# A change to a kernel

A Trainium2 kernel in raw Bass for eight cores. Each change is traced through the code before it is run; then its result is given, and at the end why.

## The inputs

From the reference program:

~~~python
kernel_name = 'mk_macaron_d1_jaxref_4096_70c49c'
~~~

The reference program's inputs, by name, type and shape, before any split over the cores:

~~~text
L0_attn_x: float32 [2, 4096, 4096]
L0_attn_Wq: float32 [4096, 4096]
L0_attn_Wk: float32 [128, 4096]
L0_attn_Wv: float32 [128, 4096]
L0_attn_Wo: float32 [4096, 4096]
L0_ffn_W_base: float32 [4096, 4096]
L0_ffn_b_base: float32 [4096]
L0_ffn_W_router: float32 [8, 4096]
L0_ffn_A: float32 [8, 16, 4096]
L0_ffn_B: float32 [8, 4096, 16]
~~~

## The kernel

This version passes the check below. Parts that the changes do not touch are left out, as marked.

~~~python
import numpy as np
import concourse.bass as bass
import concourse.mybir as mybir
from concourse.bass_utils import run_bass_kernel_spmd
from contextlib import ExitStack
F32 = mybir.dt.float32
BF16 = mybir.dt.bfloat16
AX = mybir.AxisListType
ALU = mybir.AluOpType
ACT = mybir.ActivationFunctionType
D = 4096
NC = 32
H = 32
DH = 128
OWN = 1024
EXT = 1536
NKC = EXT // 128
# ... lines 18 to 20 left out
PE, ACE, DVE, POOL, SP = "tensor", "scalar", "vector", "gpsimd", "sync"
ENGS = (SP, POOL, ACE, DVE, PE)
class Prog:
    def __init__(self):
        self.ops = {e: [] for e in ENGS}
        self.cnt = {e: 0 for e in ENGS}
    def emit(self, e, fn, waits=(), inc=True):
        self.ops[e].append((fn, tuple(t for t in waits if t is not None), e if inc else None, 1))
        if inc:
            self.cnt[e] += 1
        return (e, self.cnt[e])
    def dma(self, e, sem, out, in_, waits=()):
        self.cnt.setdefault(sem, 0)
        self.cnt[sem] += 16
        self.ops[e].append((lambda q, o=out, i=in_: q.dma_start(out=o, in_=i),
                            tuple(t for t in waits if t is not None), sem, 16))
        return (sem, self.cnt[sem])
    def drain(self, e=DVE):
        self.ops[e].append((lambda v: v.drain(), (), None, 0))
    def now(self, e):
        return (e, self.cnt[e]) if self.cnt[e] else None
def resh(ap, shape):
    names = [chr(97 + i) for i in range(len(shape))]
    return ap.rearrange("p (" + " ".join(names) + ") -> p " + " ".join(names),
                        **{n: s for n, s in zip(names, shape)})
class Region:
    def __init__(self, t, off, words):
        self.t, self.off, self.end = t, off, off + words
    def f32(self, words, shape=None):
        o = self.off
        self.off += words
        assert self.off <= self.end, (self.off, self.end)
        ap = self.t[:, o:o + words]
        return resh(ap, shape) if shape else ap
    def bf16(self, n, shape=None):
        ap = self.f32((n + 1) // 2).bitcast(BF16)
        return resh(ap, shape) if shape else ap
# ... lines 58 to 62 left out
    def again(self):
        return Region(self.t, self.off, self.end - self.off)
def build():
    nc = bass.Bass("TRN2", target_bir_lowering=False, dynamic_dma_scratch_size=2048)
    dt = lambda n, s, d=F32, k="ExternalInput": nc.dram_tensor(n, s, d, kind=k).ap()
    xp_h = dt("xp", [12, 128, NC * 128])
    xr_h = dt("xr", [3, NC, 128, 512])
    wb_h = dt("wb", [NC, 128, D])
    wq_h = dt("wq", [NC, 128, D])
# ... lines 72 to 75 left out
    wr_h = dt("wr", [128, NC * 8])
    bs_h = dt("bs", [128, D])
    bb_h = dt("bb", [128, NC])
    cos_h = dt("cosx", [3, 128, 512])
    sin_h = dt("sinx", [3, 128, 512])
    a01_h = dt("a01", [128, 16])
    vm_h = dt("vm", [128, NKC])
    eye_h = dt("eye", [128, 128])
    out_h = dt("out", [2, NC, 128, 512], F32, "ExternalOutput")
    x1h = dt("x1h", [3, NC, 128, 512], F32, "Internal")
    x2h = dt("x2h", [2, NC, 128, 512], F32, "Internal")
    ctx = ExitStack()
    E = ctx.enter_context
    arena = E(nc.sbuf_tensor("arena", [128, AW], F32))
    PS = E(nc.psum_tensor("PS", [128, 4096], F32))
    bank = lambda b: PS[:, b * 512:(b + 1) * 512]
    bankh = lambda b: PS[:, b * 512:(b + 1) * 512].bitcast(BF16)
    pr = Prog()
    root = Region(arena, 0, AW)
    cst = root.sub(1488)
    XCR = [root.sub(8192) for _ in range(3)]
# ... lines 97 to 100 left out
    xc = [r.again().bf16(NC * 512, (NC, 512)) for r in XCR]
# ... lines 102 to 104 left out
    idb = cst.bf16(128)
    onesb = cst.bf16(128)
    onesf = cst.f32(128)
    one1 = cst.f32(1)
    eps1 = cst.f32(1)
    eps4 = cst.f32(1)
    bh = cst.f32(NC)
    vmf = cst.f32(NKC)
    vmb = cst.bf16(NKC)
    a01 = cst.f32(16)
    eyef = cst.f32(128)
    rst = cst.f32(NC * 8)
    ltm = cst.f32(32, (4, 8))
    eq1 = cst.f32(32, (4, 8))
    eq2 = cst.f32(32, (4, 8))
    msk = cst.f32(32, (4, 8))
    m1 = cst.f32(4)
    m2 = cst.f32(4)
    dm = cst.f32(4)
    p1 = cst.f32(4)
    p2 = cst.f32(4)
    rcol = cst.f32(4)
    hwt = cst.bf16(512)
    msb = [cst.f32(128) for _ in range(2)]
    o1 = OR.again()
# ... lines 130 to 143 stand in the diff
    f1["rh"] = rhr.again().f32(1536)
    tabh = [rhr.f32(512) for _ in range(2)]
# ... lines 146 to 152 stand in the diff
    OT = OR.again().bf16(2 * H * 512, (2, H, 512))
    ring2 = [OR.again().f32(8192)[:, k * 512:(k + 1) * 512] for k in range(16)]
    x1r = XCR[1].again()
    f2 = dict(ar=x1r.bf16(NC * 136, (NC, 136)), bb=x1r.bf16(D),
              xs=[x1r.f32(512) for _ in range(4)], tmp=[x1r.f32(512) for _ in range(2)],
              hw=x1r.bf16(OWN))
    kv2 = KVR.again()
    f2.update(acc1=kv2.f32(1024), acc2=kv2.f32(1024), sqs=[kv2.f32(512) for _ in range(2)],
              rh=kv2.f32(1024))
    kvr = KVR.again()
    krb = kvr.bf16(EXT)
    vext = kvr.bf16(NKC * 130, (NKC, 130))
    tab = [[kvr.f32(512) for _ in range(2)] for _ in range(2)]
    att = XCR[2].again()
    sgb = [att.bf16(3072) for _ in range(2)]
# ... lines 168 to 192 stand in the diff
    def load_half(src, dst, tile=None, hf=0):
        k = stg_n[0] % 2
        stg_n[0] += 1
        assert all(q[0] != k for q in stg_q)
        stg_q.append((k, pr.dma(SP, "stg%d" % k, stg[k], src, [stg_free[k]]), dst, tile, hf))
    def cast_half(extra=None, parts=1):
        k, g, dst, tile, hf = stg_q.pop(0)
        ws = [g, extra]
        if tile is not None and tile >= 3 and hf == 0:
            free = wt_done[tile - 3].get("end")
            assert free is not None, tile
            ws.append(free)
        s3 = resh(stg[k], (16, 128))
# ... lines 206 to 210 left out
        stg_free[k] = c
        if tile is not None:
            wt_done[tile]["tok"][hf] = c
        return c
    def stage(src, dst, extra=None, parts=1):
        load_half(src, dst)
        return cast_half(extra, parts)
    wt_n = [0]
    wt_done = {}
    def wload(src, half=None, k=None):
        if half in (None, 0):
            k = wt_n[0]
            wt_n[0] += 1
            wt_done[k] = {"tok": [None, None]}
        w = wring[k % 3]
        for hf in ((0, 1) if half is None else (half,)):
            load_half(src[:, hf * 2048:(hf + 1) * 2048], w[:, hf * 16:(hf + 1) * 16, :], k, hf)
        return k
# ... lines 229 to 231 left out
    def wtile(src, parts=1, half=None, k=None):
        k = wload(src, half, k)
        for _ in ((0, 1) if half is None else (half,)):
            cast_half(None, parts)
        return k
    g_n = [0]
    bank_free = {}
    def kpart(wk, rhs_t, rdy=(), stop=False, chunks=range(NC), g=None, per=None):
        w = wring[wk % 3]
        tk = wt_done[wk]["tok"]
        if g is None:
            g = g_n[0]
            g_n[0] += 1
        b = g % 4
        tok = None
        for n, c in enumerate(chunks):
            ws = []
            if n == 0:
                ws = [tk[0], bank_free.get(b)] + list(rdy)
            if c == 16:
                ws = ws + [tk[1]]
            fin = (n == len(chunks) - 1)
            tok = pr.emit(PE, lambda t, c=c, b=b, w=w, n=n, fin=fin, r=rhs_t: t.matmul(
                bank(b), w[:, c, :], r[:, c, :], start=(n == 0), stop=(fin and stop)), ws, fin)
            if per is not None:
                per(n)
        return g, tok
    ar_free = [None, None]
    def aphase_piece(f, xct, p, rdy, lo=None):
        b = 4 + p // 2
        o = (p % 2) * 256
        tok = None
        for c in range(NC):
            ws = list(rdy) + [ar_free[p // 2]] if c == 0 else []
            tok = pr.emit(PE, lambda t, c=c, b=b, o=o, p=p: t.matmul(
                bank(b)[:, o:o + 136], xct[:, c, p * 128:(p + 1) * 128], f["ar"][:, c, :],
                start=(c == 0), stop=(c == NC - 1)), ws, c == NC - 1)
        return tok
    gt = {"d": None, "a": None, "pe": None}
    def rcolumn(f, t, r_tok, b6_free):
        rh = f["rh"][:, t * 512:(t + 1) * 512]
        tok = None
        for p in range(4):
            tok = pr.emit(PE, lambda q, p=p: q.matmul(
                bank(6)[:, p:p + 1], rh[0:1, p * 128:(p + 1) * 128], one1[0:1, 0:1],
                start=True, stop=True), [r_tok, b6_free, c_set] if p == 0 else [], p == 3)
        return pr.emit(ACE, lambda a: a.activation(rcol, bank(6)[:, 0:4], ACT.Copy), [tok, gt["d"]])
    def gating(f, t, a_tok, rc):
        arv = resh(PS[:, 4 * 512:6 * 512], (4, 256))
        pr.emit(DVE, lambda v: v.tensor_copy(ltm, arv[:, :, 128:136]), [a_tok])
        pr.drain()
        pr.emit(DVE, lambda v: v.reduce_max(m1, ltm, axis=AX.X))
        pr.drain()
        b8 = lambda x: x.unsqueeze(2).broadcast_to([128, 4, 8])
        pr.emit(DVE, lambda v: v.tensor_tensor(eq1, ltm, b8(m1), ALU.is_equal))
        pr.drain()
        pr.emit(DVE, lambda v: v.scalar_tensor_tensor(msk, eq1, -1e30, ltm, ALU.mult, ALU.add))
        pr.drain()
        pr.emit(DVE, lambda v: v.reduce_max(m2, msk, axis=AX.X))
        pr.drain()
        pr.emit(DVE, lambda v: v.tensor_tensor(eq2, msk, b8(m2), ALU.is_equal))
        pr.emit(DVE, lambda v: v.tensor_tensor(dm, m1, m2, ALU.subtract))
# ... lines 294 to 300 stand in the diff
        pr.emit(DVE, lambda v: v.tensor_tensor(eq1, eq1, eq2, ALU.add))
        pr.drain()
        h4 = resh(hwt, (4, 8, 16))
        tok = None
        for p in range(4):
            tok = pr.emit(DVE, lambda v, p=p: v.tensor_tensor(
                h4[:, p], resh(arv[:, p, 0:128], (8, 16)),
                eq1[:, p, :].unsqueeze(2).broadcast_to([128, 8, 16]), ALU.mult), [gt["pe"]] if p == 0 else [])
        gt["d"] = tok
        return tok
    def gtrans(f, t, tok):
        tp = None
        for p in range(4):
            tp = pr.emit(PE, lambda q, p=p: q.transpose(
                bankh(4)[:, p * 128:(p + 1) * 128], hwt[:, p * 128:(p + 1) * 128], idb),
                [tok] if p == 0 else [], p == 3)
        gt["pe"] = tp
        hw = pr.emit(ACE, lambda a: a.activation(
            f["hw"][:, t * 512:(t + 1) * 512], bankh(4)[:, 0:512], ACT.Copy), [tp])
        ar_free[0], ar_free[1] = hw, tok
        return hw
    def bpart(f, of, t, g, hw_tok):
        return pr.emit(PE, lambda q, b=g % 4: q.matmul(
            bank(b), f["bb"][:, of * 128:(of + 1) * 128], f["hw"][:, t * 512:(t + 1) * 512],
            start=False, stop=True), [hw_tok])
# ... lines 326 to 328 left out
    st_tok = {}
    def load_xs(f, n, src, extra=()):
# ... lines 331 to 335 left out
    def evac(f, kind, of, t, g, mm, dst, stat=True):
# ... lines 337 to 342 left out
        if kind == "ffn":
            pr.emit(DVE, lambda v: v.tensor_tensor(
                bank(b), bank(b), f["rh"][:, t * 512:(t + 1) * 512], ALU.mult), [mm, xs_ld[n]])
            pr.drain()
            ev = pr.emit(DVE, lambda v: v.scalar_tensor_tensor(
                xs, bank(b), bh[:, of:of + 1], xs, ALU.add, ALU.add))
        else:
            ev = pr.emit(DVE, lambda v: v.tensor_tensor(xs, bank(b), xs, ALU.add), [mm, xs_ld[n]])
        bank_free[b] = ev
        st = pr.dma(POOL, "st%d" % k, dst, xs, [ev])
        st_tok[(kind, of, t)] = st
        free = [st]
        s = f["sqs"][j]
        if stat == "late":
            sb = s.bitcast(BF16)
            pr.emit(ACE, lambda a: a.activation(sb[:, 0:512], xs, ACT.Copy), [ev, sqs_free[j]])
            sq = pr.emit(ACE, lambda a: a.activation(sb[:, 512:1024], xs, ACT.Square))
            late.setdefault((kind, t), []).append((sb, sq, j))
            free.append(sq)
        elif stat:
            a1 = f["acc1"][:, t * 512:(t + 1) * 512]
            a2 = f["acc2"][:, t * 512:(t + 1) * 512]
            sq = pr.emit(ACE, lambda a: a.activation(s, xs, ACT.Square), [ev, sqs_free[j]])
# ... lines 366 to 373 left out
    def stat_mm(f, kind, t, n, bm_, bs_, ws=()):
        if n == 0:
            for src, b in ((f["acc1"], bm_), (f["acc2"], bs_)):
                pr.emit(PE, lambda q, b=b, s_=src[:, t * 512:(t + 1) * 512]: q.matmul(
                    bank(b), onesf, s_, start=True, stop=False), [acc_tok[(kind, t)]] + list(ws), False)
        sb, sq, j = late[(kind, t)][n]
        pr.emit(PE, lambda q: q.matmul(bank(bm_), onesb, sb[:, 0:512], start=False, stop=(n == 2)), [sq], False)
        tok = pr.emit(PE, lambda q: q.matmul(bank(bs_), onesb, sb[:, 512:1024], start=False, stop=(n == 2)))
        sqs_free[j] = tok
        return tok
    def stat_end(f, t, bm_, bs_, tok):
        a1 = f["acc1"][:, t * 512:(t + 1) * 512]
        a2 = f["acc2"][:, t * 512:(t + 1) * 512]
        pr.emit(ACE, lambda a: a.activation(a1, bank(bm_), ACT.Copy), [tok])
        m = pr.emit(ACE, lambda a: a.activation(a2, bank(bm_), ACT.Square))
        v = pr.emit(DVE, lambda v: v.tensor_tensor(a2, bank(bs_), a2, ALU.subtract), [m])
# ... lines 390 to 499 stand in the diff
    pos = {ot: n for n, ot in enumerate(order)}
    def f1_load(n):
# ... lines 502 to 512 stand in the diff
        of, t, g = pend.pop(0)
        mm = bpart(f1, of, t, g, hw_tok[t] if of < 3 else None)
# ... lines 515 to 547 stand in the diff
        rg_ld[key] = pr.dma(SP, "rg%s" % slot_key, slot, src[t, c:c + 2].rearrange("c p n -> p c n"),
                            [rg_free.get(slot_key)] + list(waits))
    def pair_center(f, key, t, c, slot, slot_key, dst, bm_, m_tok, pe_tok, eng):
        o = dst[:, c:c + 2, :]
        if eng == DVE:
            mean = bank(bm_)
        else:
            mean = f["acc1"][:, t * 512:(t + 1) * 512]
        rg_free[slot_key] = pr.emit(eng, lambda v: v.tensor_tensor(
            o, slot, mean.unsqueeze(1).broadcast_to([128, 2, 512]), ALU.subtract),
            [rg_ld[key], m_tok, pe_tok])
        return rg_free[slot_key]
# ... lines 560 to 567 stand in the diff
            if n >= len(x1_seq):
# ... lines 569 to 575 stand in the diff
    ctr2 = {}
# ... lines 577 to 582 stand in the diff
            t, c = x1_seq[n]
            sk, sl = x1_slot(n)
# ... lines 585 to 603 stand in the diff
    stat_ws = [b6_free[0], b7_free[0], ar_free[0], ar_free[1]]
    def f1_late(t, n, ws=()):
        return stat_mm(f1, "ffn", t, n, MB[t][0], MB[t][1], ws)
    def f1_last(of, t, per=None):
        g, tok = kpart(W[of], xc[t], (), per=per)
        mm = bpart(f1, of, t, g, None)
        return g, tok, mm
    def f1_lev(of, t, g, mm):
        evac(f1, "ffn", of, t, g, mm, x1h[t, of], "late")
        f1_load(pos[(of, t)] + 4)
    def stat_done(t, tok):
        bm[t], bv[t] = stat_end(f1, t, MB[t][0], MB[t][1], tok)
    box = {}
    def at(c0, fn):
        def per(c):
            if c == c0:
                box["tok"] = fn()
        return per
    wcast()
    Wk = wload(wk_h)
    g, tok, mm = f1_last(29, 2)
    f1_lev(29, 2, g, mm)
    g, tok, mm = f1_last(30, 2, at(18, lambda: f1_late(2, 0, stat_ws)))
    f1_lev(30, 2, g, mm)
    g, tok, mm = f1_last(31, 2, at(18, lambda: f1_late(2, 1)))
    f1_lev(31, 2, g, mm)
    xdone[2] = tok
    g, tok, mm = f1_last(29, 0, at(18, lambda: f1_late(2, 2)))
    stat_done(2, box["tok"])
# ... lines 633 to 675 stand in the diff
        pr.emit(DVE, lambda v: v.tensor_tensor(dst[0], cs[0], a2, ALU.mult), [ld, evac_end, r2_tok[t]])
        cs_free[j] = tab_tok[t] = pr.emit(DVE, lambda v: v.tensor_tensor(dst[1], cs[1], a2, ALU.mult))
        pr.drain()
        return dst
    st_all = [st_tok[("ffn", 31, t)] for t in range(3)] + [st_tok[("ffn", 30, 1)], st_tok[("ffn", 29, 1)]]
    def rope(src, tb, dst, t1, t2, eng, ws, wadd=()):
        pr.emit(DVE, lambda v: v.tensor_tensor(t1, src, tb[0], ALU.mult), ws)
        pr.emit(DVE, lambda v: v.tensor_tensor(t2[0:64], src[64:128], tb[1][0:64], ALU.mult))
        e = pr.emit(DVE, lambda v: v.tensor_tensor(t2[64:128], src[0:64], tb[1][64:128], ALU.mult))
        if eng == DVE:
            pr.drain()
        return e, pr.emit(eng, lambda v: v.tensor_tensor(dst, t1, t2, ALU.add), [e] + list(wadd))
# ... lines 688 to 690 left out
    def kv_mm(t, which, per=None):
        w = wring[(Wk if which == 0 else Wv) % 3]
        tk = wt_done[Wk if which == 0 else Wv]["tok"]
        b = kv_bank[t][which]
        tok = None
        for c in range(NC):
            ws = [ctr2[(t, c)]]
            if c == 0:
                ws += [tk[0], bank_free.get(b) if b < 4 else bv[(1, 0)[b - 4]], kv_free.get(b)]
            if c == 16:
                ws += [tk[1]]
            tok = pr.emit(PE, lambda q, c=c: q.matmul(
                bank(b), w[:, c, :], xc[t][:, c, :], start=(c == 0), stop=(c == NC - 1)), ws, c == NC - 1)
            if per is not None:
                per(c)
        kv_pe[(t, which)] = tok
# ... lines 707 to 713 stand in the diff
    vtp = {}
    b7v = [None]
    def v_evac(t):
        b = kv_bank[t][1]
        j = t % 2
        kv_free[b] = pr.emit(DVE, lambda v: v.tensor_tensor(
            vTb[j], bank(b), f1["acc2"][:, t * 512:(t + 1) * 512], ALU.mult),
            [kv_pe[(t, 1)], late_end, vtp.get(j)])
    def v_trans(t):
        b = kv_bank[t][1]
        j = t % 2
        tp = None
        for p in range(4):
            tp = pr.emit(PE, lambda q, p=p: q.transpose(
                bankh(7)[:, p * 128:(p + 1) * 128], vTb[j][:, p * 128:(p + 1) * 128], idb),
                [kv_free[b], ctr0_end, b7v[0]] if p == 0 else [], p == 3)
        vtp[j] = tp
        sl = slice(t * 4, t * 4 + 4)
        pr.emit(DVE, lambda v: v.tensor_tensor(
            vext[:, sl, 0:128], resh(bankh(7)[:, 0:512], (4, 128)),
# ... lines 734 to 766 stand in the diff
    q_ev = {}
    q_rb = {}
    sc_ev = {}
    u_pe = {}
    cmb = {}
    tp_pe = {}
    o_ev = {}
    sb_n = [0]
    sb_free = {}
    av_end = {}
    kv_done = []
    def q_mm(u, per=None):
        h, hf = u // 2, u % 2
        w = wring[WQ[h] % 3]
        tk = wt_done[WQ[h]]["tok"]
        b = u % 2
        tok = None
# ... lines 784 to 811 left out
    def score(u, k):
        hf = u % 2
# ... lines 814 to 816 left out
        tok = None
# ... lines 818 to 829 left out
    def av(u, p):
        hf = u % 2
        b = 5 + p % 2
        base = 2 * (p // 2)
        tok = None
        for i in range(6):
            j = base + i
            sl = ext_slot(4 * hf + j)
            o = s_col(j, p)
            ws = []
            if i == 0:
                ws = [sc_ev[(u, 5)], cmb.get((u, p - 2)) if p >= 2 else cmb.get((u - 1, p + 2))] + kv_done
            tok = pr.emit(PE, lambda q, i=i, sl=sl, o=o: q.matmul(
                bank(b)[:, (i // 2) * 130:(i // 2) * 130 + 130], sgb[u % 2][:, o:o + 128],
                vext[:, sl, :], start=(i % 2 == 0), stop=(i % 2 == 1)), ws, i == 5)
# ... lines 845 to 874 stand in the diff
        for p in range(4):
            tp = pr.emit(PE, lambda q, p=p: q.transpose(
                bankh(7)[:, p * 128:(p + 1) * 128], obf[(u % 2) * 4 + p], idb),
                [cmb[(u, 3)], o_ev.get(u - 1), b7v[0]] if p == 0 else [], p == 3)
        tp_pe[u] = tp
        o_ev[u] = pr.emit(ACE, lambda a: a.activation(OT[:, hf, h, :], bankh(7)[:, 0:512], ACT.Copy),
                          [tp] + o_ws)
    o_ws = []
    def slot(u, filler):
        if u < NU:
# ... lines 885 to 903 stand in the diff
        filler(per)
    SC_AT = [13, 15, 18, 23, 26, 29]
    q_mm(0)
    kv_mm(1, 0)
    wt_done[Wk]["end"] = kv_pe[(1, 0)]
    wcast()
    kv_mm(1, 1)
    wt_done[Wv]["end"] = kv_pe[(1, 1)]
    v_trans(0)
# ... lines 913 to 917 left out
    kv_done = [(DVE, max(v for _, v in kv_done))]
# ... lines 919 to 922 left out
    def wo_k(of, t, rdy=(), per=None, chunks=range(NC), g=None):
        return kpart(WT[of], OT[:, t], rdy, stop=True, chunks=chunks, g=g, per=per)
    for u in range(NU):
        h, hf = u // 2, u % 2
# ... lines 927 to 932 left out
        slot(u, lambda per, u=u: q_mm(u + 1, per))
# ... lines 934 to 958 left out
    pr.ops[POOL].append((lambda q: q.drain(), (z,), None, 0))
# ... lines 960 to 982 left out
        g, mm = wo_k(of, t, [sb_free[2], sb_free[3]] if g_n[0] < 4 else [])
# ... lines 984 to 1006 left out
    def x2_load(k):
        for _ in range(k):
# ... lines 1009 to 1012 left out
            sk, sl = x2_slot(n)
# ... lines 1014 to 1016 left out
    def x2_center(k):
        for _ in range(k):
            n = x2_done[0]
            t, c = x2_seq[n]
            sk, sl = x2_slot(n)
# ... lines 1022 to 1029 left out
            ctr3[(t, c)] = ctr3[(t, c + 1)] = rg_free["x%d" % sk] = pr.emit(
                eng, lambda v, o=o, sl=sl, mean=mean: v.tensor_tensor(
# ... lines 1032 to 1036 left out
    def f2_late(t, n, ws=()):
# ... lines 1038 to 1040 left out
    for of in range(1, 29):
# ... lines 1042 to 1054 left out
        tok = None
# ... lines 1056 to 1081 left out
    def wo_last(of, t, per=None):
        g, mm = wo_k(of, t, (), per=per)
# ... lines 1084 to 1087 left out
    g, mm = wo_last(29, 0)
    wo_lev(29, 0, g, mm)
    g, mm = wo_last(30, 0, at(18, lambda: f2_late(0, 0, b2_ws)))
    wo_lev(30, 0, g, mm)
    g, mm = wo_last(31, 0, at(18, lambda: f2_late(0, 1)))
# ... lines 1093 to 1095 left out
    g, mm = wo_last(29, 1, at(18, lambda: f2_late(0, 2)))
# ... lines 1097 to 1102 left out
    g, mm = wo_last(30, 1, at(18, lambda: f2_late(1, 0, b2_ws)))
# ... lines 1104 to 1108 left out
    g, mm = wo_last(31, 1, at(18, lambda: f2_late(1, 1)))
# ... lines 1110 to 1117 left out
    def rchain2(t):
        rh = f2["rh"][:, t * 512:(t + 1) * 512]
        a2 = f2["acc2"][:, t * 512:(t + 1) * 512]
        ln = pr.emit(ACE, lambda a: a.activation(rh, a2, ACT.Ln, bias=eps4, scale=4.0), [bv2[t]])
# ... lines 1122 to 1134 left out
    def f2_k(of, t, chase=False, per=None):
        g, tok = None, None
# ... lines 1137 to 1154 left out
        pend2.append((of, t, g))
        return tok
    def f2_b():
        of, t, g = pend2.pop(0)
        mm = bpart(f2, of, t, g, hw2[t] if of < 3 else None)
        evac(f2, "ffn", of, t, g, mm, out_h[t, of], stat=False)
        f2_load(fpos[(of, t)] + 4)
        return mm
    f2_k(0, 0, True, at(18, lambda: f2_late(1, 2)))
    stat2_done(1, box["tok"])
    r0 = rchain2(0)
    x2_center(3)
    ar_free[0], ar_free[1] = bv2[0], bv2[1]
    for p in range(4):
        at_ = aphase_piece(f2, xc3[0], p, [ar2_tok])
# ... lines 1170 to 1176 stand in the diff
    r1 = rchain2(1)
    x2_center(7)
    wt_done[WF[0]]["end"] = f2_k(0, 1, True)
    wcast()
    WF[4] = wload(wb_h[4])
    for _ in range(3):
        f2_b()
# ... lines 1184 to 1190 stand in the diff
    wt_done[WF[2]]["end"] = f2_k(2, 1)
    hw2[1] = gtrans(f2, 1, g2)
    f2_k(3, 0)
    pend2.insert(0, pend2.pop())
    for _ in range(4):
        f2_b()
    for of in range(3, 32):
        if of > 3:
            if of + 2 < 32:
                wcast()
            if of + 3 < 32:
                WF[of + 3] = wload(wb_h[of + 3])
# ... lines 1203 to 1213 left out
    with nc.Block() as block:
        def mk(e):
            def run(eng):
                seen = {}
                for fn, waits, sem, by in pr.ops[e]:
                    for (we, wv) in waits:
# ... lines 1220 to 1225 left out
                    if sem is not None:
# ... lines 1227 to 1249 left out
def kernel(L0_attn_x, L0_attn_Wq, L0_attn_Wk, L0_attn_Wv, L0_attn_Wo,
           L0_ffn_W_base, L0_ffn_b_base, L0_ffn_W_router, L0_ffn_A, L0_ffn_B):
    x = np.asarray(L0_attn_x, np.float32)
    B, S, _ = x.shape
    f = lambda a: np.asarray(a, np.float32)
    wr = f(L0_ffn_W_router)
    shared = dict(
# ... lines 1257 to 1264 left out
        bb=np.ascontiguousarray(f(L0_ffn_b_base).reshape(NC, 128).T),
# ... lines 1266 to 1270 left out
    for c in range(8):
# ... lines 1272 to 1295 left out
        m.update(
            xp=np.ascontiguousarray(xs.reshape(12, 128, NC, 128).transpose(0, 3, 2, 1)).reshape(12, 128, NC * 128),
# ... lines 1298 to 1300 left out
            a01=np.ascontiguousarray(np.stack([a0, a1], axis=2).reshape(128, 16)),
# ... lines 1302 to 1312 left out
~~~

## The check

Each version is built for the chip and then run in the instruction-level simulator with its race detector on. The run must end, and the outputs must be finite and agree with the reference within bounds. A version can fail by a data race, a semaphore race, a deadlock, NaN or inf, wrong values, a read of memory that it has not written, or a refusal by the build. The simulator fills memory that was never written with NaN and refuses most reads of bytes that still belong to an earlier tile.

## Change 1, to the kernel above

~~~diff
--- before.py
+++ after.py
@@ -130,14 +130,16 @@
     ring_r = o1.sub(4736)
     ring4 = [ring_r.again().f32(4096)[:, k * 1024:(k + 1) * 1024] for k in range(4)]
     ring4 += [KVR.again().f32(4096)[:, k * 1024:(k + 1) * 1024] for k in range(4)]
+    ring4 += [None] * 4 + [XCR[2].again().f32(8192)[:, k * 1024:(k + 1) * 1024] for k in range(8)]
     f_ar = ring_r.bf16(NC * 136, (NC, 136))
-    f_sq = ring_r.bf16(NC * 128, (NC, 128))
-    f_hs = ring_r.f32(512)
+    f_dg = ring_r.f32(512)
+    f_vc = ring_r.f32(4)
     f1 = dict(ar=f_ar,
               acc1=o1.f32(1536), acc2=o1.f32(1536))
     bbr = o1.sub(2048)
     f1["bb"] = bbr.again().bf16(D)
-    csr = [bbr.f32(512) for _ in range(4)]
+    kt = [bbr.f32(512) for _ in range(2)]
+    csb = [bbr.f32(512) for _ in range(2)]
     hwr = o1.sub(768)
     f1["hw"] = hwr.bf16(EXT)
     rhr = o1.sub(1536)
@@ -146,7 +148,7 @@
     xsr = o1.sub(2048)
     f1["xs"] = [xsr.f32(512) for _ in range(4)]
     tmr = o1.sub(1024)
-    f1["tmp"] = [tmr.f32(512) for _ in range(2)]
+    csr = [tmr.f32(512) for _ in range(2)] + csb
     sqr = o1.sub(1024)
     f1["sqs"] = [sqr.again().f32(1024)[:, k * 512:(k + 1) * 512] for k in range(2)]
     vTb = [sqr.bf16(512) for _ in range(2)]
@@ -168,25 +170,16 @@
     rt1 = [att.f32(512) for _ in range(2)]
     rt2 = [att.f32(512) for _ in range(2)]
     qrb = [att.bf16(512) for _ in range(2)]
-    utm = [att.f32(128) for _ in range(4)]
+    utm = [att.f32(128) for _ in range(8)]
     obf = [att.bf16(128) for _ in range(8)]
-    usm = [att.f32(8) for _ in range(2)]
+    usm = [att.f32(16) for _ in range(2)]
     x2v = XCR[2].again().f32(8192)
     xbuf = [KVR.again().f32(4096), x2v[:, 0:4096], x2v[:, 4096:8192], SGR.again().f32(4096)]
-    pr.dma(SP, "cst", eyef, eye_h)
-    pr.dma(SP, "cst", bh, bb_h)
-    pr.dma(SP, "cst", vmf, vm_h)
-    pr.dma(SP, "cst", a01, a01_h)
-    c_cst = pr.dma(SP, "cst", rst, wr_h)
     pr.emit(DVE, lambda v: v.memset(onesb, 1.0 / D))
     pr.emit(DVE, lambda v: v.memset(onesf, 1.0 / D))
     pr.emit(DVE, lambda v: v.memset(one1, 1.0))
     pr.emit(DVE, lambda v: v.memset(eps1, EPS))
     c_set = pr.emit(DVE, lambda v: v.memset(eps4, 4.0 * EPS))
-    pr.emit(DVE, lambda v: v.tensor_copy(idb, eyef), [c_cst])
-    pr.emit(DVE, lambda v: v.tensor_copy(vmb, vmf))
-    pr.drain()
-    c_con = pr.emit(DVE, lambda v: v.tensor_scalar(bh, bh, 0.5, None, ALU.mult))
     stg_free = [None, None]
     stg_n = [0]
     stg_q = []
@@ -294,7 +287,10 @@
         pr.drain()
         d = pr.emit(DVE, lambda v: v.tensor_tensor(dm, dm, rcol, ALU.mult), [rc])
         pr.emit(ACE, lambda a: a.activation(p1, dm, ACT.Sigmoid, scale=2.0), [d])
-        s = pr.emit(ACE, lambda a: a.activation(p2, dm, ACT.Sigmoid, scale=-2.0))
+        return pr.emit(ACE, lambda a: a.activation(p2, dm, ACT.Sigmoid, scale=-2.0))
+    def gated(f, t, s):
+        arv = resh(PS[:, 4 * 512:6 * 512], (4, 256))
+        b8 = lambda x: x.unsqueeze(2).broadcast_to([128, 4, 8])
         pr.emit(DVE, lambda v: v.scalar_tensor_tensor(eq1, eq1, 2.0, b8(p1), ALU.mult, ALU.mult), [s])
         pr.emit(DVE, lambda v: v.scalar_tensor_tensor(eq2, eq2, 2.0, b8(p2), ALU.mult, ALU.mult))
         pr.drain()
@@ -390,110 +386,123 @@
         return m, v
     xp_ld = {}
     xb_free = [None] * 4
-    A0 = {}
-    def xslot(i):
-        return i % 3 if i < 8 else (0, 3)[i % 2]
+    SLOT = (0, 1, 2, 0, 1, 2, 0, 1, 0, 3, 0, 3)
     def load_piece(i):
-        k = xslot(i)
-        ex = [xb_free[k]]
-        if k == 3:
-            ex += [stg_free[0], stg_free[1]]
-        xp_ld[i] = pr.dma(SP, "xp%d" % k, xbuf[k], xp_h[i], ex)
-    hs_free = [None]
+        k = SLOT[i]
+        for hf in range(2):
+            ex = [stg_free[hf]] if k == 3 else [xb_free[k]]
+            xp_ld[(i, hf)] = pr.dma(SP, "xp%d%s" % (k, "ab"[hf]), xbuf[k][:, hf * 2048:(hf + 1) * 2048],
+                                    xp_h[i][:, hf * 2048:(hf + 1) * 2048], ex)
     msb_free = [None, None]
     b6_free = [None]
     b7_free = [None]
-    sq_free = [None]
+    cast_tok = {}
     mean_tok = {}
     ctr_tok = {}
-    var_tok = {}
     ap_tok = {}
+    def xsl(i, hf=None):
+        t, p = i // 4, i % 4
+        cs = slice(0, NC) if hf is None else slice(hf * 16, hf * 16 + 16)
+        return xc[t][:, cs, p * 128:(p + 1) * 128]
+    def piece_cast(i):
+        k = SLOT[i]
+        for hf in range(2):
+            x = resh(xbuf[k], (NC, 128))[:, hf * 16:hf * 16 + 16, :]
+            cast_tok[(i, hf)] = pr.emit(ACE, lambda a, x=x, hf=hf: a.activation(xsl(i, hf), x, ACT.Copy),
+                                        [xp_ld[(i, hf)]] + ([xb_free[1], xb_free[2]] if i == 8 else []))
     def piece_mean(i):
-        x = xbuf[xslot(i)]
-        pr.emit(POOL, lambda q: q.tensor_tensor(f_hs, x[:, 0:512], x[:, 512:1024], ALU.add),
-                [xp_ld[i], hs_free[0]])
-        tok = pr.now(POOL)
-        for k in range(2, 8):
-            tok = pr.emit(POOL, lambda q, k=k: q.tensor_tensor(
-                f_hs, f_hs, x[:, k * 512:(k + 1) * 512], ALU.add), [tok])
         mm = None
-        for k in range(4):
-            mm = pr.emit(PE, lambda t, k=k: t.matmul(
-                bank(6)[:, 0:128], onesf, f_hs[:, k * 128:(k + 1) * 128], start=(k == 0), stop=(k == 3)),
-                [tok, b6_free[0], c_set] if k == 0 else [], k == 3)
-        hs_free[0] = mm
+        for c in range(NC):
+            ws = [cast_tok[(i, c // 16)]] if c % 16 == 0 else []
+            if c == 0:
+                ws += [b6_free[0], c_set]
+            mm = pr.emit(PE, lambda t, c=c: t.matmul(
+                bank(6)[:, 0:128], onesb, xsl(i)[:, c, :], start=(c == 0), stop=(c == NC - 1)), ws, c == NC - 1)
         j = i % 2
-        mean_tok[i] = b6_free[0] = pr.emit(ACE, lambda a: a.activation(
-            msb[j], bank(6)[:, 0:128], ACT.Copy), [mm, msb_free[j]])
-    def piece_center(i):
-        t, p = i // 4, i % 4
-        k = xslot(i)
-        x = resh(xbuf[k], (NC, 128))
-        o = xc[t][:, :, p * 128:(p + 1) * 128]
-        ws = [mean_tok[i], xp_ld[i]]
-        if i == 8:
-            ws += [xb_free[1], xb_free[2]]
-        ctr_tok[i] = xb_free[k] = msb_free[i % 2] = pr.emit(DVE, lambda v, j=i % 2: v.tensor_tensor(
-            o, x, msb[j].unsqueeze(1).broadcast_to([128, NC, 128]), ALU.subtract), ws)
+        mean_tok[i] = b6_free[0] = pr.emit(DVE, lambda v: v.tensor_copy(msb[j], bank(6)[:, 0:128]), [mm])
+        pr.drain()
+        k = SLOT[i]
+        ctr_tok[i] = xb_free[k] = pr.emit(DVE, lambda v: v.tensor_tensor(
+            xsl(i), resh(xbuf[k], (NC, 128)), msb[j].unsqueeze(1).broadcast_to([128, NC, 128]), ALU.subtract))
         if k == 3:
             stg_free[0] = stg_free[1] = ctr_tok[i]
-    def piece_var(i):
+    def piece_ag(i):
         t, p = i // 4, i % 4
-        o = xc[t][:, :, p * 128:(p + 1) * 128]
-        sq = pr.emit(ACE, lambda a: a.activation(f_sq, o, ACT.Square), [ctr_tok[i], sq_free[0]])
-        mm = None
+        b = 4 + p // 2
+        o = (p % 2) * 256
+        tok = None
         for c in range(NC):
-            mm = pr.emit(PE, lambda q, c=c, p=p: q.matmul(
-                bank(7)[:, p * 128:(p + 1) * 128], onesb, f_sq[:, c, :],
-                start=(c == 0), stop=(c == NC - 1)),
-                [sq, b7_free[0]] if c == 0 else [], c == NC - 1)
-        sq_free[0] = mm
-        var_tok[i] = mm
+            ws = [ctr_tok[i], ar_tok, ar_free[p // 2], b7_free[0]] if c == 0 else []
+            pr.emit(PE, lambda q, c=c: q.matmul(
+                bank(b)[:, o:o + 136], xsl(i)[:, c, :], f1["ar"][:, c, :],
+                start=(c == 0), stop=(c == NC - 1)), ws, False)
+            tok = pr.emit(PE, lambda q, c=c: q.matmul(
+                bank(7)[:, p * 128:(p + 1) * 128], xsl(i)[:, c, :], xsl(i)[:, c, :],
+                start=(c == 0), stop=(c == NC - 1)), [], c == NC - 1)
+        ap_tok[i] = tok
     def rchain(f, t, src, tok):
         rh = f["rh"][:, t * 512:(t + 1) * 512]
-        s = pr.emit(ACE, lambda a: a.activation(rh, src, ACT.Sqrt, bias=eps4, scale=4.0), [tok, c_set])
-        r = pr.emit(DVE, lambda v: v.reciprocal(rh, rh), [s])
-        return s, r
+        ln = pr.emit(ACE, lambda a: a.activation(rh, src, ACT.Ln, bias=eps4, scale=4.0), [tok, c_set])
+        return ln, pr.emit(ACE, lambda a: a.activation(rh, rh, ACT.Exp, scale=-0.5), [ln])
+    dg_free = [None]
+    hw_tok = {}
+    rh_ok = {}
+    gate = {}
+    def gate_a(t):
+        G = resh(bank(7), (4, 128))
+        D4 = resh(f_dg, (4, 128))
+        d = b7_free[0] = pr.emit(DVE, lambda v: v.tensor_tensor(
+            D4, G, eyef.unsqueeze(1).broadcast_to([128, 4, 128]), ALU.mult), [ap_tok[4 * t + 3], dg_free[0]])
+        gate["dg"] = d
+        pr.drain()
+        vc = pr.emit(DVE, lambda v: v.reduce_sum(f_vc, D4, axis=AX.X))
+        ln = pr.emit(ACE, lambda a: a.activation(rcol, f_vc, ACT.Ln, bias=eps4, scale=4.0 / D), [vc, gt["d"]])
+        rc = pr.emit(ACE, lambda a: a.activation(rcol, rcol, ACT.Exp, scale=-0.5), [ln])
+        gate["s"] = gating(f1, t, ap_tok[4 * t + 3], rc)
+    def gate_b(t):
+        mm = pr.emit(PE, lambda q: q.matmul(bank(6), onesf, f_dg, start=True, stop=True),
+                     [gate["dg"], b6_free[0]])
+        dg_free[0] = mm
+        b6_free[0], rh_ok[t] = rchain(f1, t, bank(6), mm)
+    def gate_c(t):
+        gate["hw"] = gated(f1, t, gate["s"])
+    def gate_d(t):
+        hw = gtrans(f1, t, gate["hw"])
+        hw_tok[t] = (ACE, max(hw[1], bb_tok[1], rh_ok[t][1]))
     load_piece(0)
+    pr.dma(SP, "cst", eyef, eye_h)
+    pr.dma(SP, "cst", bh, bb_h)
+    pr.dma(SP, "cst", vmf, vm_h)
+    pr.dma(SP, "cst", a01, a01_h)
+    c_cst = pr.dma(SP, "cst", rst, wr_h)
+    piece_cast(0)
+    pr.emit(DVE, lambda v: v.tensor_copy(idb, eyef), [c_cst])
+    pr.emit(DVE, lambda v: v.tensor_copy(vmb, vmf))
+    pr.emit(DVE, lambda v: v.tensor_scalar(bh, bh, 0.5, None, ALU.mult))
+    memz = pr.emit(DVE, lambda v: v.memset(f1["acc1"], 0.0))
+    memz = pr.emit(DVE, lambda v: v.memset(f1["acc2"], 0.0))
+    pr.ops[POOL].append((lambda q: q.drain(), (memz,), None, 0))
+    W = {}
+    W[0] = wtile(wb_h[0])
+    piece_mean(0)
+    load_piece(1)
+    load_piece(2)
+    piece_cast(1)
+    piece_mean(1)
+    piece_cast(2)
+    piece_mean(2)
+    load_piece(3)
+    piece_cast(3)
+    piece_mean(3)
     pr.emit(ACE, lambda a: a.activation(f1["ar"][:, :, 128:136], resh(rst, (NC, 8)), ACT.Copy), [c_cst])
     stage(wa_h[:, 0:2048], f1["ar"][:, 0:16, 0:128])
     ar_tok = stage(wa_h[:, 2048:4096], f1["ar"][:, 16:32, 0:128])
-    load_piece(1)
-    load_piece(2)
-    W = {}
-    W[0] = wtile(wb_h[0])
-    memz = pr.emit(DVE, lambda v: v.memset(f1["acc1"], 0.0))
-    memz = pr.emit(DVE, lambda v: v.memset(f1["acc2"], 0.0))
-    pr.ops[POOL].append((lambda q: q.drain(), (memz,), None, 0))
-    def piece_work(i):
-        piece_center(i)
-        ap_tok[i] = aphase_piece(f1, xc[i // 4], i % 4, [ctr_tok[i], ar_tok])
-        piece_var(i)
-    LD_AFTER = {4: 7, 5: 9, 6: 8, 8: 10, 9: 11}
-    bb_tok = [None]
-    piece_mean(0)
-    for i in range(4):
-        if i + 1 < 8:
-            piece_mean(i + 1) if i + 1 in xp_ld else None
-        piece_work(i)
-        if i == 0:
-            load_piece(3)
-            W[1] = wtile(wb_h[1])
-        if i == 1:
-            load_piece(4)
-            W[2] = wtile(wb_h[2])
-        if i == 2:
-            load_piece(5)
-            stage(bs_h[:, 0:2048], resh(f1["bb"], (NC, 128))[:, 0:16, :])
-            bb_tok[0] = stage(bs_h[:, 2048:4096], resh(f1["bb"], (NC, 128))[:, 16:32, :])
-        if i == 3:
-            load_piece(6)
-    hw_tok = {}
-    def tile_gate(t):
-        s, r = rchain(f1, t, bank(7), var_tok[4 * t + 3])
-        b7_free[0] = s
-        rc = b6_free[0] = rcolumn(f1, t, r, b6_free[0])
-        hw_tok[t] = gtrans(f1, t, gating(f1, t, ap_tok[4 * t + 3], rc))
+    load_piece(4)
+    piece_cast(4)
+    W[1] = wtile(wb_h[1])
+    load_piece(5)
+    piece_cast(5)
+    W[2] = wtile(wb_h[2])
     order = [(of, t) for t in range(3) for of in range(3)]
     order += [(of, t) for of in range(3, 29) for t in range(3)]
     order += [(of, t) for t in (2, 0, 1) for of in range(29, 32)]
@@ -502,11 +511,9 @@
         if n < len(order):
             of, t = order[n]
             load_xs(f1, n, xr_h[t, of])
-    for n in range(4):
-        f1_load(n)
     pend = []
-    def f1_k(of, t, rdy=()):
-        g, tok = kpart(W[of], xc[t], rdy)
+    def f1_k(of, t, rdy=(), per=None):
+        g, tok = kpart(W[of], xc[t], rdy, per=per)
         pend.append((of, t, g))
         return tok
     def f1_b():
@@ -515,33 +522,65 @@
         evac(f1, "ffn", of, t, g, mm, x1h[t, of])
         f1_load(pos[(of, t)] + 4)
         return mm
-    for t in range(3):
-        nxt = list(range(4 * t + 4, 4 * t + 8)) if t < 2 else []
-        rdy = [ctr_tok[4 * t + 3], bb_tok[0]]
-        for of in range(3):
-            if of == 0:
-                tile_gate(t)
-            wt_done[W[of]]["end"] = f1_k(of, t, rdy)
-            if nxt and of < 3:
-                i = nxt.pop(0)
-                if i not in mean_tok:
-                    piece_mean(i)
-                if i + 1 < 12 and i + 1 in xp_ld and i + 1 not in mean_tok:
-                    piece_mean(i + 1)
-                piece_work(i)
-                if i in LD_AFTER:
-                    load_piece(LD_AFTER[i])
-        while pend:
-            f1_b()
-        while nxt:
-            i = nxt.pop(0)
-            if i not in mean_tok:
-                piece_mean(i)
-            if i + 1 < 12 and i + 1 in xp_ld and i + 1 not in mean_tok:
-                piece_mean(i + 1)
-            piece_work(i)
-            if i in LD_AFTER:
-                load_piece(LD_AFTER[i])
+    def first(of, t, per=None):
+        wt_done[W[of]]["end"] = f1_k(of, t, [ctr_tok[4 * t + 3]], per)
+    first(0, 0)
+    piece_mean(4)
+    piece_ag(0)
+    piece_ag(1)
+    first(1, 0)
+    piece_mean(5)
+    piece_ag(2)
+    piece_ag(3)
+    load_piece(6)
+    piece_cast(6)
+    stage(bs_h[:, 0:2048], resh(f1["bb"], (NC, 128))[:, 0:16, :])
+    bb_tok = stage(bs_h[:, 2048:4096], resh(f1["bb"], (NC, 128))[:, 16:32, :])
+    load_piece(7)
+    piece_cast(7)
+    for n in range(4):
+        f1_load(n)
+    piece_mean(6)
+    first(2, 0)
+    gate_a(0)
+    piece_mean(7)
+    gate_c(0)
+    load_piece(8)
+    load_piece(9)
+    piece_cast(8)
+    piece_cast(9)
+    first(0, 1, lambda c: gate_b(0) if c == 4 else None)
+    gate_d(0)
+    piece_mean(8)
+    load_piece(10)
+    for _ in range(3):
+        f1_b()
+    piece_mean(9)
+    load_piece(11)
+    piece_ag(4)
+    piece_ag(5)
+    first(1, 1)
+    piece_cast(10)
+    piece_cast(11)
+    piece_ag(6)
+    piece_ag(7)
+    piece_mean(10)
+    first(2, 1)
+    gate_a(1)
+    piece_mean(11)
+    gate_c(1)
+    first(0, 2, lambda c: gate_b(1) if c == 4 else None)
+    gate_d(1)
+    for _ in range(3):
+        f1_b()
+    piece_ag(8)
+    piece_ag(9)
+    first(1, 2)
+    piece_ag(10)
+    piece_ag(11)
+    gate_a(2)
+    first(2, 2, lambda c: gate_b(2) if c == 12 else None)
+    gate_c(2)
     rg_ld = {}
     rg_free = {}
     def pair_load(key, src, t, c, slot, slot_key, waits):
@@ -560,8 +599,10 @@
     x1_seq = [(t, c) for t in (2, 0, 1) for c in range(0, NC, 2)]
     x1_n = [0]
     def x1_slot(n):
-        k = n % 8 if n < 32 else n % 4
+        k = n % 8 if n < 32 else (n - 24 if 36 <= n < 44 else n % 4)
         return k, resh(ring4[k], (2, 512))
+    def x1_ready(n):
+        return n - 8 if n < 36 else (n - 12 if n >= 44 else 0)
     def x1_load(k):
         for _ in range(k):
             n = x1_n[0]
@@ -569,7 +610,7 @@
                 return
             t, c = x1_seq[n]
             sk, sl = x1_slot(n)
-            pair_load(n, x1h, t, c, sl, sk, [st_tok[("ffn", c, t)], st_tok[("ffn", c + 1, t)]] + rg_ws)
+            pair_load(n, x1h, t, c, sl, sk, [st_tok[("ffn", c, t)], st_tok[("ffn", c + 1, t)]] + rg_ws + [halo[0]])
             x1_n[0] += 1
     bm = {}
     bv = {}
@@ -577,6 +618,13 @@
     xdone = {}
     MB = {2: (6, 4), 0: (7, 5), 1: (6, 4)}
     x1_done = [0]
+    halo = [None]
+    cs_free = [None, None]
+    cs_ld = {}
+    def cs_load(t, j, waits=()):
+        cs = csr[2 * j:2 * j + 2]
+        pr.dma(SP, "cs%d" % j, cs[0], cos_h[t], [cs_free[j]] + list(waits))
+        cs_ld[t] = pr.dma(SP, "cs%d" % j, cs[1], sin_h[t])
     def x1_center(k):
         for _ in range(k):
             n = x1_done[0]
@@ -585,19 +633,26 @@
             ctr2[(t, c)] = ctr2[(t, c + 1)] = pair_center(
                 f1, n, t, c, sl, sk, xc[t], MB[t][0], bm[t], xdone[t], POOL if n % 4 == 3 else DVE)
             x1_done[0] += 1
-            while x1_n[0] < len(x1_seq) and x1_n[0] - (8 if x1_n[0] < 36 else 4) <= n:
+            while x1_n[0] < len(x1_seq) and x1_ready(x1_n[0]) <= n and not (x1_n[0] == 36 and halo[0] is None):
                 x1_load(1)
-    rg_ws = [hw_tok[2], sq_free[0], hs_free[0], xb_free[0]]
+    rg_ws = [dg_free[0], xb_free[0], pr.now(PE), pr.now(ACE)]
     W[3] = wtile(wb_h[3])
     W[4] = wtile(wb_h[4])
     W[5] = wload(wb_h[5])
+    f1_k(3, 0)
+    gate_d(2)
+    for _ in range(3):
+        f1_b()
     for of in range(3, 29):
         wcast()
         if of + 3 < 32:
             W[of + 3] = wload(wb_h[of + 3])
         for t in range(3):
-            tok = f1_k(of, t)
+            if (of, t) != (3, 0):
+                tok = f1_k(of, t)
             f1_b()
+            if (of, t) == (20, 0):
+                cs_load(2, 0)
             if of == 25:
                 x1_load(4 if t == 0 else 2)
         wt_done[W[of]]["end"] = tok
@@ -633,43 +688,43 @@
     x1_center(2)
     f1_lev(29, 0, g, mm)
     g, tok, mm = f1_last(30, 0, at(18, lambda: f1_late(0, 0, stat_ws)))
-    x1_center(5)
+    x1_center(4)
     f1_lev(30, 0, g, mm)
     g, tok, mm = f1_last(31, 0, at(18, lambda: f1_late(0, 1)))
-    x1_center(5)
+    x1_center(4)
     f1_lev(31, 0, g, mm)
     xdone[0] = tok
     g, tok, mm = f1_last(29, 1, at(18, lambda: f1_late(0, 2)))
     wt_done[W[29]]["end"] = tok
     x1_center(4)
-    c2_end = [pr.now(DVE)]
     stat_done(0, box["tok"])
     f1_lev(29, 1, g, mm)
     wcast()
     Wv = wload(wv_h)
     g, tok, mm = f1_last(30, 1)
     wt_done[W[30]]["end"] = tok
-    x1_center(5)
+    x1_center(2)
+    c2_end = [pr.now(DVE)]
+    x1_center(2)
     f1_lev(30, 1, g, mm)
     wcast()
     WQ = {0: wload(wq_h[0])}
     g, tok, mm = f1_last(31, 1, at(18, lambda: f1_late(1, 0, c2_end)))
     wt_done[W[31]]["end"] = tok
-    x1_center(5)
+    x1_center(3)
     f1_lev(31, 1, g, mm)
     wcast()
     xdone[1] = tok
     f1_end = tok
     kv_free = {}
-    cs_free = [None, None]
     tab_tok = {}
     r2_tok = {}
     evac_end = pr.now(DVE)
+    cs_load(0, 1, [f1_end])
     def tables(t, j):
         a2 = f1["acc2"][:, t * 512:(t + 1) * 512]
         cs = csr[2 * j:2 * j + 2]
-        pr.dma(SP, "cs%d" % j, cs[0], cos_h[t], [f1_end, cs_free[j]])
-        ld = pr.dma(SP, "cs%d" % j, cs[1], sin_h[t])
+        ld = cs_ld[t]
         ln = pr.emit(ACE, lambda a: a.activation(a2, a2, ACT.Ln, bias=eps1, scale=1.0), [bv[t]])
         r2_tok[t] = pr.emit(ACE, lambda a: a.activation(a2, a2, ACT.Exp, scale=-0.5), [ln])
         dst = tabh if t == 2 else tab[t]
@@ -707,7 +762,7 @@
         return tok
     def k_evac(t, tb):
         b = kv_bank[t][0]
-        e, k = rope(bank(b), tb, krb[:, t * 512:(t + 1) * 512], f1["tmp"][0], f1["tmp"][1], DVE,
+        e, k = rope(bank(b), tb, krb[:, t * 512:(t + 1) * 512], kt[0], kt[1], DVE,
                     [kv_pe[(t, 0)]] + kvr_ws)
         kv_free[b] = e
         kv_ev[(t, 0)] = k
@@ -734,33 +789,34 @@
             vmb[:, sl].unsqueeze(2).broadcast_to([128, 4, 128]), ALU.mult), [tp])
         kv_ev[(t, 1)] = b7v[0] = pr.emit(DVE, lambda v: v.tensor_copy(
             vext[:, sl, 128:129], vmb[:, sl].unsqueeze(2)))
-    WQ[1] = wload(wq_h[1])
     def late1(c):
         if c in (10, 18):
             box["tok"] = f1_late(1, 1 if c == 10 else 2)
     kv_mm(2, 0, late1)
     late_end = box["tok"]
-    x1_center(3)
+    x1_center(4)
     stat_done(1, late_end)
     tb2 = tables(2, 0)
-    x1_center(3)
+    cs_load(1, 0)
+    x1_center(7)
     ctr0_end = pr.now(DVE)
     kvr_ws = [rg_free[k] for k in range(4, 8)]
-    kv_mm(2, 1)
+    halo[0] = kv_mm(2, 1)
+    x1_load(8)
     k_evac(2, tb2)
     bank_free[0] = kv_free[0]
-    x1_center(4)
     kv_mm(0, 0)
     v_evac(2)
     bank_free[1] = kv_free[1]
-    x1_center(3)
+    x1_center(5)
+    WQ[1] = wload(wq_h[1])
     tb0 = tables(0, 1)
     kv_mm(0, 1)
     v_trans(2)
     k_evac(0, tb0)
     x1_center(4)
     v_evac(0)
-    x1_center(5)
+    x1_center(7)
     pr.emit(DVE, lambda v: v.memset(vext[:, :, 129:130], 0.0))
     NU = 2 * H
     q_pe = {}
@@ -845,30 +901,39 @@
         u_pe[(u, p)] = tok
         if p == 3:
             av_end[u] = tok
-    def combine(u, p):
+    def combine(u, w):
         hf = u % 2
-        b = 5 + p % 2
-        U = bank(b)
-        j = p % 2
-        sm = usm[j]
-        s0 = U[:, 128:129]
-        win = bass.AP(s0.tensor, s0.offset, [s0.ap[0], (130, 2), (130, 2)])
-        Q = hf * 4 + p
-        ob = obf[(u % 2) * 4 + p]
-        pr.emit(DVE, lambda v: v.reduce_sum(sm[:, 0:2], win, axis=AX.X), [u_pe[(u, p)]])
-        pr.drain()
-        pr.emit(DVE, lambda v: v.reciprocal(sm[:, 2:4], sm[:, 0:2]))
-        pr.drain()
-        pr.emit(DVE, lambda v: v.tensor_tensor(sm[:, 4:6], sm[:, 2:4], a01[:, 2 * Q:2 * Q + 2], ALU.mult))
-        pr.drain()
-        pr.emit(DVE, lambda v: v.tensor_tensor(sm[:, 6:7], sm[:, 4:5], sm[:, 5:6], ALU.add))
-        t1, t2 = utm[2 * j], utm[2 * j + 1]
-        pr.emit(DVE, lambda v: v.tensor_scalar(t1, U[:, 0:128], sm[:, 4:5], None, ALU.mult))
-        pr.drain()
-        pr.emit(DVE, lambda v: v.scalar_tensor_tensor(t2, U[:, 130:258], sm[:, 6:7], t1, ALU.mult, ALU.add))
-        pr.drain()
-        cmb[(u, p)] = pr.emit(DVE, lambda v: v.scalar_tensor_tensor(
-            ob, U[:, 260:388], sm[:, 5:6], t2, ALU.mult, ALU.add), [tp_pe.get(u - 2)])
+        sm = usm[w]
+        s0 = bank(5)[:, 128:129]
+        win = bass.AP(s0.tensor, s0.offset, [s0.ap[0], (512, 2), (130, 2), (130, 2)])
+        Q = hf * 4 + 2 * w
+        pr.emit(DVE, lambda v: v.reduce_sum(resh(sm[:, 0:4], (2, 2)), win, axis=AX.X), [u_pe[(u, 2 * w + 1)]])
+        pr.drain()
+        pr.emit(DVE, lambda v: v.reciprocal(sm[:, 4:8], sm[:, 0:4]))
+        pr.drain()
+        m = pr.emit(DVE, lambda v: v.tensor_tensor(sm[:, 8:12], sm[:, 4:8], a01[:, 2 * Q:2 * Q + 4], ALU.mult),
+                    [t1_done.get((u - 1, w))])
+        pr.drain()
+        m2 = resh(sm[:, 8:12], (2, 2))
+        pr.emit(DVE, lambda v: v.tensor_tensor(sm[:, 12:14].unsqueeze(2), m2[:, :, 0:1], m2[:, :, 1:2], ALU.add))
+        t1 = []
+        for i in range(2):
+            t = pr.emit(ACE, lambda a, i=i: a.activation(
+                utm[4 * w + i], bank(5 + i)[:, 0:128], ACT.Copy, scale=sm[:, 8 + 2 * i:9 + 2 * i]),
+                [m, cmb.get((u - 1, 2 * w + i))])
+            t1.append(t)
+        t1_done[(u, w)] = t1[1]
+        pr.drain()
+        for i in range(2):
+            U = bank(5 + i)
+            t1a, t2a = utm[4 * w + i], utm[4 * w + 2 + i]
+            ob = obf[(u % 2) * 4 + 2 * w + i]
+            pr.emit(DVE, lambda v, U=U, t1a=t1a, t2a=t2a, i=i: v.scalar_tensor_tensor(
+                t2a, U[:, 130:258], sm[:, 12 + i:13 + i], t1a, ALU.mult, ALU.add), [t1[i]])
+            pr.drain()
+            cmb[(u, 2 * w + i)] = pr.emit(DVE, lambda v, U=U, t2a=t2a, ob=ob, i=i: v.scalar_tensor_tensor(
+                ob, U[:, 260:388], sm[:, 9 + 2 * i:10 + 2 * i], t2a, ALU.mult, ALU.add), [tp_pe.get(u - 2)])
+    t1_done = {}
     def trans(u):
         h, hf = u // 2, u % 2
         tp = None
@@ -885,19 +950,17 @@
             q_rope(u)
         def per(c):
             if u >= 1 and u - 1 < NU:
-                if c == 0:
+                if c == 1:
                     av(u - 1, 0)
-                    combine(u - 1, 0)
                 if c == 4:
                     av(u - 1, 1)
-                    combine(u - 1, 1)
-                if c == 16:
+                    combine(u - 1, 0)
+                if c == 17:
                     av(u - 1, 2)
-                    combine(u - 1, 2)
                 if c == 21:
                     av(u - 1, 3)
-                    combine(u - 1, 3)
-            if u >= 2 and u - 2 < NU and c == 2:
+                    combine(u - 1, 1)
+            if u >= 2 and u - 2 < NU and c == 8:
                 trans(u - 2)
             if u < NU and c in SC_AT:
                 score(u, SC_AT.index(c))
@@ -1170,7 +1233,7 @@
     f2_k(1, 0)
     rc2 = rcolumn(f2, 0, r0, None)
     b6_free[0] = rc2
-    g2 = gating(f2, 0, at_, rc2)
+    g2 = gated(f2, 0, gating(f2, 0, at_, rc2))
     x2_center(6)
     f2_k(2, 0)
     hw2[0] = gtrans(f2, 0, g2)
@@ -1184,7 +1247,7 @@
     for p in range(4):
         at_ = aphase_piece(f2, xc3[1], p, [])
     rc2 = rcolumn(f2, 1, r1, b6_free[0])
-    g2 = gating(f2, 1, at_, rc2)
+    g2 = gated(f2, 1, gating(f2, 1, at_, rc2))
     wt_done[WF[1]]["end"] = f2_k(1, 1)
     wcast()
     WF[5] = wload(wb_h[5])
~~~

### Trace

**Step 1, the hunks in order.**
- Ring hunk: `ring4` gains four None entries and eight 1024-word slots over XCR[2]. `f_sq` and `f_hs` go; `f_dg` and `f_vc` come in `ring_r`. `kt` and `csb` split `bbr`.
- `csr` becomes `tmr` (two tiles) plus `csb`, and `f1["tmp"]` goes.
- `utm` becomes 8 tiles, `usm` becomes 16 words. Constant loads move later.
- `gating` splits into `gating` and `gated`.
- Phase A is rewritten: half-piece loads, ACT cast, mean on bank 6, A and Gram products on banks 4, 5 and 7, then `gate_a` to `gate_d`.
- x1 loading: `x1_slot`, `x1_ready`, `halo`, `cs_load`. The x1_center counts and table loads are re-timed.
- `combine` works on pairs over banks 5 and 6, with ACT taking the first product. `av` and `trans` shift.
- The f2 gating calls are wrapped.

**Step 2, piece slots.** `SLOT = (0,1,2,0,1,2,0,1,0,3,0,3)`. Does each reload follow its predecessor's centering? Load 3 (slot 0) follows piece_mean(0). Load 6 follows mean(3), 7 follows mean(4), 8 follows mean(6), 10 follows mean(8). Load 11 (slot 3) waits `stg_free`, which mean(9) set to ctr_tok[9]. Piece_cast(8) writes XCR[2], where xbuf[1] and xbuf[2] live, and waits `xb_free[1], xb_free[2]`, by then ctr 7 and ctr 5. All reloads are ordered.

**Step 3, mean in place.** PE reads the cast xsl, DVE copies bank 6 after `[mm]`, and DVE then overwrites xsl behind a drain. PE's read precedes through mm, and ACT's cast precedes through PE. `b6_free` is the DVE copy, which the next mean waits for. Closed.

**Step 4, Gram gate.** In bank 7, four 128-column groups are opened and closed one after another; the interleaved A group is in bank 4 or 5, so no zero region is shared. The diagonal times `onesf` (1/D) gives the variance per column, and the row sum with `scale=4.0 / D` gives the same per token. piece_ag(4) waits b7_free from gate_a(0) and ar_free from gate_d(0), both emitted earlier. `f_dg` is released by `dg_free[0] = mm`. `hw_tok` takes a max of ACT counts with bb_tok[1]; the engine of bb_tok is in left-out lines 206 to 210.

**Step 5, ring reuse.** n=0..31 use n%8, 32..35 use slots 0..3, 36..43 use 12..19, 44..47 use 0..3. x1_ready(32)=24, which is slot 0's last user; x1_ready(44)=32, again slot 0. n=36 stops while `halo[0] is None`. The printed center calls run 2+4+4+4+2+2+3=21, then 4 and 7 make 32, then 5+4+7=16 make 48. `c2_end` falls after n=15, so bank 6's t=2 mean readers on DVE are done. `kvr_ws` is taken after n=31, so KVR slots 4 to 7 are finished.

**Step 6, slots 12..19 over XCR[2].** The DMAs wait `halo[0] = kv_mm(2, 1)`, PE's last read of xc[2]. The later tenants are sgb, rt1 and others. POOL reads slots 15 and 19 at n=39 and 43; kv_mm(1, 0) waits every `ctr2[(1, c)]`, and DVE's K evacuation of tile 1 waits for that product. The place of that call is in lines 913 to 917, left out; nothing printed shows a fault.

**Step 7, combine.** The window reads banks 5 and 6 after u_pe(u, 2w+1). ACT reads bank 5 then 6; DVE's bank 5 step waits t1[0] and its bank 6 step waits t1[1], so the two never share a bank. utm is rewritten after cmb(u-1, 2w+i), and sm[8:12] after t1_done. av(u, p) for p≥2 waits cmb(u, p-2). The AP has three free dims, and usm needs 14 of 16 words. Closed.

**Step 8, the table tiles.** `bbr` has 2048 words, and `f1["bb"] = bbr.again().bf16(D)` covers all of them. `kt` takes words 0..1023. `csb[0]` is words 1024..1535 and `csb[1]` is 1536..2047. `csr[2]` and `csr[3]` are csb. Column block `of` of bb occupies words 64·of to 64·of+63, so of=31 is words 1984..2047, inside csr[3].

The new call is `cs_load(0, 1, [f1_end])`, which sends cos to csr[2] and sin to csr[3]. What does f1_end cover? `f1_last` runs `g, tok = kpart(...)`, then `mm = bpart(...)`, and returns both; `f1_end = tok`. So f1_end is the count N of the last kpart matmul. bpart(31, 1) is emitted after it, has count N+1, and reads bb words 1984..2047.

**Step 9, can another wait close it?** The sin DMA has no waits of its own; on SP it stands behind the cos DMA's wait for PE count N, with `cs_free[1]` None. Earlier on SP are the x1 loads from x1_center(3), which wait for centers n up to 20. Those DVE instructions are emitted before `f1_lev(31, 1, g, mm)`, so they do not follow mm. f1_lev issues its store on POOL, and `f1_load(pos[(31,1)] + 4)` is past the end of `order`. The following `wcast()` is by name a cast; its body is among the left-out lines 229 to 231. Nothing printed makes SP wait for N+1.

Before the change, the same csr[3] load stood in `tables(0, 1)`, after x1 loads whose centers DVE ran behind evac(31, 1), and that evac waits mm. That indirect order is lost by the move. The first table load under f1_end used words 0..1023, blocks 0 to 15, long finished.

PE completes matmuls in order, but count N says nothing of N+1. The Trainium skill (DMA: Bandwidth & Descriptors) places semaphore waits on the issuing sequencer, before dispatch, so the DMA starts with no further check.

**Step 10, the other table loads.** `cs_load(2, 0)` fills tmr, which no printed line uses in that phase. `cs_load(1, 0)` follows tables(2, 0), which set cs_free[0]. Both hold. Whether a left-out line still names `f1["tmp"]` is not shown.

**Step 11, weighing.** Phase A, the ring, the gates and combine close on printed waits. The sin table's write over bb block 31 is unordered with the `bpart` matmul of (31, 1) on every schedule, although the DMA's latency would usually keep the values right. The forecast is a data race on SBUF between the SP DMA's write to csr[3] and PE's read in bpart(31, 1).

Verdict before the run: it fails with a data race (chance of passing: 14 in 100).

### Result

The version failed with a data race.

~~~text
RaceCondition: Single-core race (core 0)
WRITE(arena) without proper synchronization with prior op READ(arena) which is PE instruction #4355, but this WRITE is only synchronized with PE instructions through #4354. The current op is SDMA packets on HWDGE queue of SP (qSPDynamicHW) engines 0,1,2,3,4,5,6,7,8,9,10,11,12,13,14,15 (#231 on engine 0).
Prior Instruction I-13786 :  PE Matmult out=[dt.float32@PS_set+1536:[[4096, 128], [1, 512]]] in=[dt.bfloat16@arena_set+72352:[[113568, 128], [1, 512]], dt.bfloat16@arena_set+71712:[[113568, 128], [1, 128]]] start_tensor_calc=False stop_tensor_calc=True tile_size=(128, 128) tile_position=(0, 0)  update:S[s_tensor]++1
Current Instruction I-653 :  SP DMACopy out=[dt.float32@arena_set+35408:[[56784, 128], [1, 512]]] in=[dt.float32@sinx_set:[[512, 128], [1, 512]]] queue=qSPDynamicHW mode=Copy oob_is_err=True cce_op=AluOpType.bypass single_packet=False ant_dge_precooked=True  update:S[s_cs1]+=16
~~~

## Trying a fix

Steps 8 and 9 found this fault. PE #4355 is bpart(31, 1), reading bb block 31 from word 71712/2 = 35856, inside csr[3], which starts at 35408. The sin DMA is covered only through #4354, the kpart matmul that `f1_end` stands for. The table load must wait for mm, the token of `bpart`'s matmul.

~~~diff
--- before.py
+++ after.py
@@ -716,5 +716,5 @@
     wcast()
     xdone[1] = tok
-    f1_end = tok
+    f1_end = mm
     kv_free = {}
     tab_tok = {}
~~~

With f1_end = mm the cos DMA on SP waits for PE #4355, and the sin DMA is issued behind it. That matmul has no hardware token to wait for and needs no table, so no cycle arises. The early cs_load stays. No other printed wait misses a reader of bbr. The remaining risk is a second fault that this race hid, in the halo slots or the paired combine, whose surroundings are partly left out. Chance of passing: 77 in 100.

The patched version passed the check.

The pass confirms that waiting for `mm` closes the reported race and that no second fault showed in the simulator; the patched version was not run on a chip. It cures the fault: both table DMAs now stay behind the last reader of bb. The early `cs_load` stays. The forecast's "hardware token" is wrong: `bpart` takes a gate token, `hw_tok`, and gets None here.

## Why change 1 failed

The message's rule decides: a DMA's write must be synchronised with an engine's prior read of its bytes, and of that engine's own instructions a count covers only those up to it. Before the change, DVE's evacuation of (31, 1) waited for `bpart`'s matmul and stood in front of the centers that SP's queue waited for. On a chip nothing orders the pair either, but the matmul stands right behind the counted one and the DMA page gives about 0.6 µs to the first byte, so whether data would be damaged is unclear (not run).

The trace in hindsight. The forecast before the run was right, and steps 8 and 9 decided it.

One slip in step 9: "Those DVE instructions", said of centers n up to 20. Centers with `n % 4 == 3`, such as n=19, run on POOL; the conclusion stands.

The result settles step 9's doubt about `wcast()`: no unseen wait held the DMA back. Step 4 (the engine of bb_tok), step 6 (left-out lines 913 to 917) and step 10 (other uses of `f1["tmp"]`) rested on unseen lines. The patched version, whose one edited line sets the token behind this wait, passed, so no fault there showed in the simulator.

To carry over. When a write, such as a DMA's, is moved earlier into a buffer that other instructions read, check that its waits, directly or through other waits, cover the last instruction that reads those bytes and not only the one emitted just before it, and recheck the indirect order that the old place gave.
